# A change to a kernel

A Trainium2 kernel in raw Bass. Each change is traced through the code before it is run; then its result is given, and at the end why.

## The inputs

The reference program's inputs, by name, type and shape:

~~~text
L0_attn_x: float32 [4, 2048, 256]
L0_attn_in_proj_w: float32 [256, 768]
L0_attn_in_proj_b: float32 [768]
L0_attn_out_proj_w: float32 [256, 256]
L0_attn_out_proj_b: float32 [256]
L0_attn_freqs: float32 [2, 3]
L0_attn_mlp_w1: float32 [2, 7, 64]
L0_attn_mlp_b1: float32 [2, 64]
L0_attn_mlp_w2: float32 [2, 64, 64]
L0_attn_mlp_b2: float32 [2, 64]
L0_attn_mlp_w3: float32 [2, 64, 256]
L0_attn_mlp_b3: float32 [2, 256]
L0_attn_decay: float32 [2, 256]
L0_attn_conv_w: float32 [2, 3, 1, 256]
L0_attn_conv_b: float32 [2, 256]
L0_attn_gate_w: float32 [2, 256, 256]
L0_attn_gate_b: float32 [2, 256]
L0_ffn_fast_b: float32 [16, 16]
L0_ffn_w_fc: float32 [1024, 256]
L0_ffn_w_proj: float32 [256, 1024]
L0_ffn_u: float32 [1024, 16]
L0_ffn_v: float32 [16, 256]
L0_ffn_gate: float32 []
~~~

## The kernel

This version passes the check below. Parts that the changes do not touch are left out, as marked.

~~~python
from contextlib import ExitStack
import concourse.bass as bass
from concourse import mybir
F32 = mybir.dt.float32
F32R = mybir.dt.float32r
I32 = mybir.dt.int32
ALU = mybir.AluOpType
ACT = mybir.ActivationFunctionType
AX = mybir.AxisListType
P = 128
B, L, D = 4, 2048, 256
KT = D // P
HID, RANK = 1024, 16
HT = HID // P
ORDERS, FO, EMB = 2, 64, 3
CH = 512
TT = CH // P
CPB = L // CH
NCH = B * CPB
NA = L // P
BW = 64
SIDES = P // BW
SLOTS_V = D // SIDES
TB = CH // BW
NB = L // BW
PADDED = BW - 1 + L
NEAR = 5
MID = 2
FARS = (NB - NEAR - MID) // NEAR
MID_FROM = (NEAR - 1) * BW + 1
FAR_FROM = (NEAR + MID - 1) * BW + 1
GC = 8
PAIR = GC // SIDES // SIDES
GROUPS = ORDERS * D // GC
GPI = D // GC // (NCH // ORDERS)
ITERS = NCH // ORDERS
ROUND = 12582912.0
TWO_PI = 6.283185
LEAST_NORMAL = 1.17549435e-38
SLOTS = 4
TIME_ROW = 64
def setup_stage(nc, hbm, ident, bv_row, flag, V, GC1, Wv, Win, Wgate, eps, half, load_first, norm, weff):
    (in_w, in_b, out_b, freqs, w1, b1, w2, b2, w3, b3, decay, gate_w, fast_b, w_fc, w_proj, u, v, gate,
     filters, fc_hi, fc_lo, proj_t, scales) = hbm
    with ExitStack() as ctx:
        def sb(name, shape, dt=F32):
            return ctx.enter_context(nc.sbuf_tensor(name, shape, dt))
        def sem(name):
            return ctx.enter_context(nc.semaphore(name))
        Vf = V[:, :, :, :].rearrange("p c n a -> p (c n a)")
        Gf = GC1[:, :, :, :].rearrange("p c n a -> p (c n a)")
        hT = Vf[:, 0:4 * L].rearrange("p (w j) -> p w j", w=4)
        fc_nat = Vf[:, 8192:10240].rearrange("p (m d) -> p m d", m=HT)
# ... lines 54 to 95 left out
        ps = ctx.enter_context(nc.psum_tensor("ps_setup", [P, 8, 512], F32))
# ... lines 97 to 99 left out
        FREQ_LOADS, RANK_LOADS, FILTER_LOADS, PROJ_LOADS, TERN_LOADS = 4, 4, 11, 5, 2
# ... lines 101 to 113 left out
        ctx.enter_context(nc.allow_non_contiguous_dma(reason="a few small vectors, one value a partition"))
        block = ctx.enter_context(nc.Block())
        @block.sync
        def _(sp):
            def load(dst, src, s):
                sp.dma_start(dst, src).then_inc(s, 16)
            sp.wait_ge(zeros_ready, 1)
            for o in range(ORDERS):
                for half_ in range(2):
                    at = 32 * o + half_ * EMB
                    load(freq[at:at + EMB, :], freqs[o:o + 1, :].rearrange("o k -> k o"), freq_in)
            load(us[:, :, :], u.rearrange("(m p) r -> p m r", p=P), rank_in)
            load(vs[:, :], v, rank_in)
            load(fbT[:, :], fast_b.rearrange("i j -> j i"), rank_in)
            load(gcol[:, :], bass.AP(gate.tensor, 0, [[0, P], [1, 1]]), rank_in)
            load(dec[:, :], bass.AP(decay.tensor, 0, [[1, P], [P, ORDERS * KT]]), filter_in)
            sp.wait_ge(zeros_ready, 4)
            for o in range(ORDERS):
                load(w1s[32 * o:32 * o + 2 * EMB, o * FO:(o + 1) * FO], w1[o, 0:2 * EMB, :], filter_in)
            load(w1s[TIME_ROW:TIME_ROW + 1, :].rearrange("p (o f) -> p o f", o=ORDERS),
                 bass.AP(w1.tensor, 2 * EMB * FO, [[1, 1], [(2 * EMB + 1) * FO, ORDERS], [1, FO]]), filter_in)
            load(b1s[:, :], bass.AP(b1.tensor, 0, [[1, ORDERS * FO], [1, 1]]), filter_in)
            load(b2s[:, :], bass.AP(b2.tensor, 0, [[1, ORDERS * FO], [1, 1]]), filter_in)
            load(b3s[:, :], bass.AP(b3.tensor, 0, [[1, P], [P, ORDERS * KT]]), filter_in)
            for o in range(ORDERS):
                rows = slice(o * FO, (o + 1) * FO)
                load(w2s[rows, rows], w2[o], filter_in)
                load(w3s[rows, o, :], w3[o], filter_in)
            load(fc_nat, w_fc.rearrange("(m p) d -> p m d", p=P), tern_in)
            load(pr_nat, w_proj.rearrange("(k p) h -> p k h", p=P), tern_in)
            rows_in = in_w.rearrange("(k p) c -> p k c", p=P)
            load(win_f[:, :, :], rows_in[:, :, D:3 * D], proj_in)
            load(gw_f[:, :, :], gate_w.rearrange("o (k p) c -> p (o k) c", p=P), proj_in)
            load(Wv[:, :, :], rows_in[:, :, 0:D], proj_in)
            for side in range(SIDES):
                load(bv_row[side * BW:(side + 1) * BW, :].rearrange("p (h c) -> p h c", h=KT),
                     bass.AP(in_b.tensor, side * BW, [[0, BW], [P, KT], [1, BW]]), proj_in)
            load_first(sp)
            rows = filters.rearrange("(w p) j -> p w j", p=P)
            sp.wait_ge(pad_ready, 1)
            load(rows[:, 0:KT, L:PADDED], zpad[:, 0:KT, :], stored)
            load(rows[:, KT:2 * KT, 0:BW - 1], zpad[:, KT:2 * KT, :], stored)
            by_input = filters[0:D].rearrange("(x k l) j -> x k l j", k=KT, l=PAIR)
            by_output = filters[D:2 * D].rearrange("(k g s l) j -> k g s l j", k=KT, s=SIDES, l=PAIR)
            for w in range(4):
                sp.wait_ge(h_ready, w + 1)
                at = 0 if w < KT else BW - 1
                o, k = w // KT, w % KT
                if o == 0:
                    load(by_input[:, k, :, at:at + L], hT[:, w, :], stored)
                else:
                    for side in range(SIDES):
                        load(by_output[k, :, side, :, at:at + L], hT[side * BW:(side + 1) * BW, w, :], stored)
            sp.wait_ge(weff_hi_ready, 1)
            load(fc_hi, weff_hi[:, :, :].bitcast(F32), stored)
            sp.wait_ge(weff_lo_ready, 1)
            load(fc_lo, weff_lo[:, :, :].bitcast(F32), stored)
            sp.wait_ge(proj_ready, 1)
            load(proj_t, projT.rearrange("p (m d) -> p m d", m=HT), stored)
            sp.wait_ge(srow_ready, 1)
            load(scales, srow[0:1, :], stored)
            sp.wait_ge(stored, 16 * 12)
            sp.wait_ge(proj_in, 16 * PROJ_LOADS)
        @block.gpsimd
        def _(pool):
            pool.iota(jint, [[1, L]], base=0, channel_multiplier=0).then_inc(iota_ready, 1)
            pool.iota(prow[:, :], [[0, 1]], base=0, channel_multiplier=1).then_inc(iota_ready, 1)
            pool.memset(ident[:, :], 0.0).then_inc(ident_zero, 1)
            pool.wait_ge(ident_zero, 1)
            pool.affine_select(out=ident[:, :], in_=ident[:, :], compare_op=ALU.not_equal, fill=1.0, base=0,
                               pattern=[[-1, P]], channel_multiplier=1).then_inc(ident_ready, 1)
            pool.memset(eps[:, :], 1e-5).then_inc(eps_ready, 1)
            pool.memset(half[:, :], -0.5).then_inc(eps_ready, 1)
            pool.wait_ge(eps_ready, 2)
            rstd(pool, 0, True)
            normalise(pool, 0, 0)
        @block.vector
        def _(dve):
# ... lines 192 to 256 left out
            for k in range(KT):
                last = dve.tensor_scalar(diag[:, k, :], ident[:, :], psc[:, k:k + 1], None, ALU.mult)
            last.then_inc(diag_ready, 1)
            filter_tile(3)
# ... lines 261 to 274 left out
            link(dve.tensor_scalar(reach[:, :], reach[:, :], LEAST_NORMAL, None, ALU.is_ge))
            dve.tensor_copy(flag[:, :], reach[:, :])
        @block.scalar
        def _(act):
            act.wait_ge(uT_mm, 1)
            act.activation(uT[:, :], ps[0:RANK, 0:2, :].rearrange("p a b -> p (a b)"), ACT.Copy).then_inc(rank_ready, 1)
            act.wait_ge(m1_mm, 1)
            act.activation(m1[:, :], ps[0:RANK, 2, 0:D], ACT.Identity, scale=gcol[0:RANK, :]).then_inc(rank_ready, 1)
            act.wait_ge(t_ready, 1)
            act.activation(enc[TIME_ROW:TIME_ROW + 1, :], t[TIME_ROW:TIME_ROW + 1, :], ACT.Copy).then_inc(t_row_ready, 1)
            act.wait_ge(angle_ready, 1)
            act.activation(enc[0:TIME_ROW, :], enc[0:TIME_ROW, :], ACT.Sin, scale=TWO_PI).then_inc(enc_ready, 1)
            def window(w):
                act.activation(hT[:, w, :], t[:, ::-1] if w < KT else t, ACT.Exp, scale=ndec[:, w:w + 1]).then_inc(win_ready, 1)
            act.wait_ge(ndec_ready, 1)
            window(0)
            window(1)
            act.wait_ge(l1_mm, 1)
            act.activation(h1, lower, ACT.Gelu, bias=b1s[:, :]).then_inc(h1_ready, 1)
            act.wait_ge(proj_in, 16 * PROJ_LOADS)
            act.activation(Win[0][:, :, :], win_f[:, :, :], ACT.Copy).then_inc(hi_ready, 1)
            act.wait_ge(l2_mm, 1)
            act.activation(h2, lower, ACT.Gelu, bias=b2s[:, :]).then_inc(h2_ready, 1)
            act.activation(Wgate[0][:, :, :], gw_f[:, :, :], ACT.Copy).then_inc(hi_ready, 1)
            window(2)
            window(3)
            act.wait_ge(weff_mm, 1)
            act.activation(weff_hi[:, :, :].rearrange("p k h -> p (k h)"), upper, ACT.Copy).then_inc(weff_hi_ready, 1)
            act.wait_ge(projT_mm, 1)
            act.activation(projT, lower, ACT.Copy).then_inc(proj_ready, 1)
        @block.tensor
        def _(pe):
            pe.wait_ge(rank_in, 16 * RANK_LOADS)
            pe.wait_ge(ident_ready, 1)
            for m in range(HT):
                last = pe.transpose(ps[0:RANK, m // 4, (m % 4) * P:(m % 4 + 1) * P], us[:, m, :], ident[:, :])
            last.then_inc(uT_mm, 1)
            pe.matmul(ps[0:RANK, 2, 0:D], fbT[:, :], vs[:, :], start=True, stop=True).then_inc(m1_mm, 1)
            pe.wait_ge(rank_ready, 2)
            for m in range(HT):
                last = pe.matmul(ps[:, 4 + m // 2, (m % 2) * D:(m % 2 + 1) * D], uT[:, m * P:(m + 1) * P], m1[:, :],
                                 start=True, stop=True)
            last.then_inc(rank_mm, 1)
            pe.wait_ge(filter_in, 16 * FILTER_LOADS)
            pe.wait_ge(t_row_ready, 1)
            pe.wait_ge(enc_ready, 1)
            for j in range(4):
                last = pe.matmul(ps[:, j, :], w1s[:, :], enc[:, j * 512:j * 512 + 512], start=True, stop=True)
            last.then_inc(l1_mm, 1)
            pe.wait_ge(h1_ready, 1)
            for j in range(4):
                last = pe.matmul(ps[:, j, :], w2s[:, :], h1[:, j * 512:j * 512 + 512], start=True, stop=True)
            last.then_inc(l2_mm, 1)
            pe.wait_ge(h2_ready, 1)
            pe.wait_ge(tern_ready, 1)
            for w in range(4):
                if w >= 2:
                    pe.wait_ge(h_ready, w - 1)
                o, c = w // KT, w % KT
                for j in range(4):
                    last = pe.matmul(ps[:, 4 * (1 - w % 2) + j, :], w3s[:, o, c * P:(c + 1) * P], h2[:, j * 512:j * 512 + 512],
                                     start=True, stop=True)
                last.then_inc(l3_mm, 1)
            pe.wait_ge(h_ready, 3)
            for k in range(KT):
                for m in range(HT):
                    last = pe.transpose(ps[:, 4 + 2 * k + m // 4, (m % 4) * P:(m % 4 + 1) * P], fc_tern[:, m, k * P:(k + 1) * P], ident[:, :])
            last.then_inc(weff_mm, 1)
            pe.wait_ge(tern_ready, 2)
            pe.wait_ge(h_ready, 4)
            for m in range(HT):
                for k in range(KT):
                    last = pe.transpose(ps[:, m // 2, (m % 2) * D + k * P:(m % 2) * D + (k + 1) * P],
                                        pr_tern[:, k, m * P:(m + 1) * P], ident[:, :])
            last.then_inc(projT_mm, 1)
            pe.wait_ge(diag_ready, 1)
            pe.wait_ge(weff_lo_ready, 1)
            pe.matmul(ps[:, 4, 0:D], ones[:, :], diag[:, :, :].rearrange("p k c -> p (k c)"), start=True, stop=True).then_inc(srow_mm, 1)
            pe.wait_ge(peak_ready, 9)
            for i in range(2):
                for w in range(4):
                    last = pe.transpose(ps[0:1, 5 + i, w * P:(w + 1) * P], peaks[:, i, w:w + 1], ident[:, :])
            last.then_inc(peakT_mm, 1)
def wait_alone(eng, sem, value, passed):
    eng.wait_ge(sem, value)
    eng.sem_inc(passed, 1)
# ... lines 361 to 400 left out
def project_stage(nc, x, xnT_hbm, gc2_hbm, ident, bv_row, V, GC1, Wv, Win, Wgate, eps, xt, x_loaded, xn_ready, norm, taps, bias_in, gc2_saved, xn, xcs, load_ahead):
    with ExitStack() as ctx:
        def sb(name, shape, dt=F32):
            return ctx.enter_context(nc.sbuf_tensor(name, shape, dt))
        def sem(name):
            return ctx.enter_context(nc.semaphore(name))
# ... lines 407 to 413 left out
        pT = ctx.enter_context(nc.psum_tensor("pT", [P, KT, CH], F32))
        pn = ctx.enter_context(nc.psum_tensor("pn", [P, TB, SLOTS_V], F32))
        pc = ctx.enter_context(nc.psum_tensor("pc", [P, 4, CH], F32))
# ... lines 417 to 432 left out
        ctx.enter_context(nc.allow_non_contiguous_dma(reason="a few small vectors, one value a partition"))
# ... lines 434 to 448 left out
        def mixed(c):
            return xc_blocks[:, :, c, :] if c < KT else blocks(xc[:, c, :])
# ... lines 451 to 456 left out
        def _(sp):
            sp.sem_inc(gc2_saved, 16)
            def load_x(c, c0):
                sp.dma_start(xt[c0 % 2][:, :, :], x_tile(x, c)).then_inc(x_loaded[c0 % 2], 16)
            def step(s, s0):
                front, ahead, back = has(s0)
                if s0 + 3 < NCH:
                    wait_alone(sp, xT_mm, s + 2, sp_passed)
                    load_x(s + 3, s0 + 3)
                if ahead:
                    for part, done in ((0, xn_hi_done), (1, xn_split)):
                        wait_alone(sp, done, s + 2, sp_passed)
                        sp.dma_start(xnT_hbm[part, bass.ds(s + 1, 1)].rearrange("c p k t -> (c p) k t"),
                                     xn[part][:, :, :].bitcast(F32)).then_inc(xn_saved[part], 16)
                if s0 == NCH:
                    sp.wait_ge(xT_mm, NCH)
                    sp.wait_ge(v_mm, NCH)
                    sp.wait_ge(ctrl_mm, 4 * NCH)
                    for part in range(2):
                        sp.wait_ge(xn_saved[part], 16 * NCH)
                    load_ahead[0](sp)
                if back:
                    wait_alone(sp, gc_done, 4 * s + 4, sp_passed)
                    sp.dma_start(gc2_hbm[bass.ds(s - 1, 1)].rearrange("c p k t -> (c p) k t"), xc[:, KT:2 * KT, :]).then_inc(gc2_saved, 16)
            steps(sp, step)
        @block.gpsimd
        def _(pool):
            def step(s, s0):
                if s0 + 2 < NCH:
                    rstd(pool, s + 2)
                    normalise(pool, s + 2, s0 + 2)
            steps(pool, step)
            pool.wait_ge(gate_mm, 4 * NCH + KT)
            pool.wait_ge(xn_saved[0], 16 * NCH)
            pool.wait_ge(xn_saved[1], 16 * NCH)
            load_ahead[1](pool)
# ... lines 493 to 564 left out
        def _(act):
            act.activation(table[:, :], eps[:, 0:1], ACT.Sigmoid)
            act.wait_ge(bias_in, 16 * 11)
            def step(s, s0):
# ... lines 569 to 599 left out
                if back:
                    act.wait_ge(gc2_saved, 16 * s)
                first_tap(2)
                high(1)
# ... lines 604 to 618 left out
                if back:
# ... lines 620 to 622 left out
                    pk = (s0 - 1) % 4
                    act.activation(GC1[:, :, bass.ds(batch(act, s - 1, s0 - 1), 1), TB * pk:TB * pk + TB].rearrange("p c n a -> p c (n a)"),
                                   pn[:, :, :].rearrange("p i c -> p c i"), ACT.Copy).then_inc(gc1_stored, 1)
            steps(act, step)
        @block.tensor
        def _(pe):
# ... lines 629 to 631 left out
            def step(s, s0):
# ... lines 633 to 659 left out
                        else:
                            pe.wait_ge(gc_done, 4 * s - 4 + c + 1)
                        for k in range(KT):
                            ws = slice(co * P, (co + 1) * P)
                            last = split_mm(pe, pc[:, c, :], (Wgate[0][:, KT * o + k, ws], Wgate[1][:, KT * o + k, ws]),
                                            (xcs[o][0][:, k, :], xcs[o][1][:, k, :]), k == 0, k == KT - 1)
                        last.then_inc(gate_mm, 1)
                if back:
                    gates(0)
                if ahead:
                    pe.wait_ge(xn_ready, s + 2)
                    if s0 >= 0:
                        pe.wait_ge(xnT_done, s + 1)
                        pe.wait_ge(xn_hi_done, s + 1)
                    for k in range(KT):
                        for i in range(TT):
                            last = pe.transpose(pT[:, k, i * P:(i + 1) * P], xt[(s0 + 1) % 2][:, i, k * P:(k + 1) * P], ident[:, :])
                    last.then_inc(xT_mm, 1)
                if back:
                    gates(1)
                    pe.wait_ge(gc_done, 4 * s + KT)
                    if front:
                        pe.wait_ge(v_stored, s + 1)
                    else:
                        pe.wait_ge(gc1_stored, s)
                    for i in range(TB):
                        last = pe.transpose(pn[:, TB - 1 - i, :], xc_blocks[:, i, :, :].rearrange("p k j -> p (k j)"), ident[:, :])
                    last.then_inc(gcT_mm, 1)
            steps(pe, step)
def lags(order, A0, count):
    return BW * (NB - A0 - count) if order == 0 else BW * A0
def channels(m, g):
    return m * (GPI * PAIR) + g * PAIR
def mix_stage(nc, load_output, xf_saved, gc2_saved, x, filters, fc_hi, fc_lo, proj_t, xnT_hbm, xf_hbm, out_b, scales, flag, V, GC1, T, wfc, xm, T_loaded, w_in, xn_loaded, load_T, load_tokens):
    with ExitStack() as ctx:
        def sb(name, shape, dt=F32):
            return ctx.enter_context(nc.sbuf_tensor(name, shape, dt))
        def sem(name):
            return ctx.enter_context(nc.semaphore(name))
        wproj = sb("wproj", [P, HT, D], F32R)
        Tmid = [sb(f"Tmid{i}", [P, SIDES * PAIR, MID * BW]) for i in range(2)]
        vwin = [sb(f"vwin{i}", [P, SIDES, PAIR, B, NB]) for i in range(2)]
        srow = sb("srow", [P, D])
        xb = sb("xb", [P, TT, D])
        bo_row = sb("bo_row", [P, D])
        r = [sb(f"r{i}", [P, CH]) for i in range(2)]
        r_hi = [sb(f"r_hi{i}", [P, CH], F32R) for i in range(2)]
        r_lo = [sb(f"r_lo{i}", [P, CH], F32R) for i in range(2)]
        py = [ctx.enter_context(nc.psum_tensor(f"py{i}", [P, SIDES, 2 * PAIR, B, NB], F32)) for i in range(2)]
        pf = [ctx.enter_context(nc.psum_tensor(f"pf{i}", [P, CH], F32)) for i in range(2)]
        pp = ctx.enter_context(nc.psum_tensor("pp", [P, TT, D], F32))
        bo_in, srow_in = sem("bo_in"), sem("srow_in")
        sp_passed, pool_passed, pe_passed = sem("sp_passed"), sem("pool_passed"), sem("pe_passed")
        group_mm, window_done = sem("group_mm"), sem("window_done")
        far_loaded, far_used = sem("far_loaded"), sem("far_used")
        y_out = sem("y_out")
        mid_loaded = [sem(f"mid_loaded{i}") for i in range(2)]
        xb_loaded, xb_biased = sem("xb_loaded"), sem("xb_biased")
        scaled = sem("scaled")
        xf_ready = sem("xf_ready")
        fc_mm = sem("fc_mm")
        relu_done = sem("relu_done")
        sq_done, r_hi_done = sem("sq_done"), sem("r_hi_done")
        r_split = sem("r_split")
        proj_mm = sem("proj_mm")
        ctx.enter_context(nc.allow_non_contiguous_dma(reason="a few small vectors, one value a partition"))
        block = ctx.enter_context(nc.Block())
        Vs = V[:, :, :, :].rearrange("p (b c) n a -> p b c (n a)", b=SIDES)
        Gs = GC1[:, :, :, :].rearrange("p (b c) n a -> p b c (n a)", b=SIDES)
        def lagging(eng, order, body):
            if order == 0:
# ... lines 731 to 734 left out
        def _(sp):
            sp.sem_inc(group_mm, 2)
            for i in range(2):
                sp.sem_inc(mid_loaded[i], 16 * SIDES)
            tail = sp.value_load(flag[0:1, 0:1], min_val=0, max_val=1)
            def loads(order, far):
                def body(m, it, first):
                    for g in range(GPI):
                        G = it * GPI + g
                        def load(buf, A0, count, s):
                            load_T(sp, buf, order, channels(m, g), A0, count, s)
                        if not first or g:
                            wait_alone(sp, group_mm, G + 1, sp_passed)
                            load(T[g % 2], 0, NEAR, T_loaded[g % 2])
                        middle = sp.value_load(flag[0:1, bass.ds(G + 1, 1)], min_val=0, max_val=1)
                        with sp.If(middle > 0):
                            load(Tmid[g % 2], NEAR, MID, mid_loaded[g % 2])
                        with sp.Else():
                            wait_alone(sp, mid_loaded[g % 2], it * (GPI * 8 * SIDES) + (g // 2 + 1) * (16 * SIDES), sp_passed)
                            sp.sem_inc(mid_loaded[g % 2], 16 * SIDES)
                        if far:
                            wait_alone(sp, group_mm, G + 2, sp_passed)
                            for j in range(FARS):
                                load(T[1 - g % 2], NEAR + MID + NEAR * j, NEAR, far_loaded)
                                wait_alone(sp, far_used, G * FARS + (j + 1), sp_passed)
                lagging(sp, order, body)
            with sp.If(tail > 0):
                for order in range(ORDERS):
                    loads(order, True)
            with sp.Else():
                for order in range(ORDERS):
                    loads(order, False)
            sp.wait_ge(y_out, GROUPS // ORDERS + 2)
            sp.wait_ge(xf_saved, 16 * SLOTS)
            load_output(sp)
        @block.gpsimd
        def _(pool):
            x_tiles = x.rearrange("n (q i p) d -> (n q) p i d", i=TT, p=P)
            def load_xn(c, i):
                load_tokens(pool, c, i)
            def load_xb(it, first=False):
                if not first:
                    wait_alone(pool, xf_saved, it * 16, pool_passed)
                pool.dma_start(xb[:, :, :], x_tiles[bass.ds(it, 1)].rearrange("c p i d -> (c p) i d")).then_inc(xb_loaded, 16)
                wait_alone(pool, xb_loaded, it * 16 + 16, pool_passed)
                pool.tensor_tensor(xb[:, :, :], xb[:, :, :], bo_row[:, :].unsqueeze(1).broadcast_to([P, TT, D]), ALU.add).then_inc(xb_biased, 1)
            def save_xf(it):
                wait_alone(pool, xf_ready, it + 2, pool_passed)
                pool.dma_start(xf_hbm[bass.ds(it, 1)].rearrange("c p i d -> (c p) i d"), xb[:, :, :]).then_inc(xf_saved, 16)
            pool.dma_start(bo_row[:, :], bass.AP(out_b.tensor, 0, [[0, P], [1, D]])).then_inc(bo_in, 16)
            pool.dma_start(srow[:, :], bass.AP(scales.tensor, 0, [[0, P], [1, D]])).then_inc(srow_in, 16)
            pool.wait_ge(xn_loaded, 32)
            load_xn(1, 1)
            pool.wait_ge(bo_in, 16)
            load_xb(0, True)
            with pool.Fori(0, NCH // 2 - 1) as pair:
                for i in range(2):
                    c = pair * 2 + (1 + i)
                    wait_alone(pool, fc_mm, c * HT + HT, pool_passed)
                    wait_alone(pool, xn_loaded, c * 32 + 32, pool_passed)
                    load_xn(c + 1, i)
                    save_xf(c - 1)
                    load_xb(c)
            save_xf(NCH - 2)
            load_xb(NCH - 1)
            save_xf(NCH - 1)
        @block.vector
        def _(dve):
            dve.wait_ge(gc2_saved, 16 * NCH + 16)
            dve.sem_inc(y_out, 2)
            dve.sem_inc(r_split, 2)
            dve.wait_ge(srow_in, 16)
            def scale(it):
                dve.wait_ge(proj_mm, it * HT + HT + 2)
                dve.tensor_tensor(pp[:, :, :], pp[:, :, :], srow[:, :].unsqueeze(1).broadcast_to([P, TT, D]), ALU.mult).then_inc(scaled, 1)
            def add(it):
                dve.wait_ge(scaled, it + 1)
                dve.wait_ge(xb_biased, it + 1)
                dve.tensor_tensor(xb[:, :, :], pp[:, :, :], xb[:, :, :], ALU.add).then_inc(xf_ready, 1)
            def square(it, m):
                j = m % 2
                dve.wait_ge(relu_done, it * HT + (m + 3))
                dve.tensor_tensor(r[j][:, :], r[j][:, :], r[j][:, :], ALU.mult).then_inc(sq_done, 1)
            def low(it, m):
                j = m % 2
                dve.wait_ge(r_hi_done, it * HT + (m + 1))
                dve.tensor_tensor(r_lo[j][:, :], r[j][:, :], r_hi[j][:, :].bitcast(F32), ALU.subtract).then_inc(r_split, 1)
            def body(order, m, it, first):
                for g in range(GPI):
                    G = it * GPI + g
                    closing = g == 0 and not first
                    out = Vs[:, :, bass.ds(channels(m, g), PAIR), :]
                    y = py[g % 2][:, :, 0:PAIR, :, :].rearrange("p r l n a -> p r l (n a)")
                    dve.wait_ge(group_mm, G + 3)
                    if order == 0:
                        dve.tensor_tensor(out, y, Gs[:, :, bass.ds(channels(m, g), PAIR), :], ALU.mult).then_inc(y_out, 1)
                    else:
                        dve.tensor_copy(out, y).then_inc(y_out, 1)
                    square(it, 2 * g)
                    if closing:
                        scale(it - 1)
                    low(it, 2 * g)
                    if closing:
                        add(it - 1)
                    square(it, 2 * g + 1)
                    low(it, 2 * g + 1)
            for order in range(ORDERS):
                lagging(dve, order, lambda m, it, first: body(order, m, it, first))
            scale(NCH - 1)
            add(NCH - 1)
        @block.scalar
        def _(act):
            act.dma_start(wproj[:, :, :].bitcast(F32), proj_t).then_inc(w_in[2], 16)
            act.sem_inc(relu_done, 2)
            def window(order, m, it, g):
                G = it * GPI + g
                act.wait_ge(group_mm, G + 1)
                if order:
                    act.wait_ge(y_out, G - GROUPS // ORDERS + 3)
                act.activation(vwin[g % 2][:, :, :, :, :].rearrange("p b l n a -> p b l (n a)"),
                               Vs[:, :, bass.ds(channels(m, g), PAIR), :], ACT.Copy).then_inc(window_done, 1)
            def activate(it, m):
                uu, j = it * HT + m, m % 2
                act.wait_ge(fc_mm, uu + HT + 1)
                act.wait_ge(r_split, uu + 1)
                act.activation(r[j][:, :], pf[j][:, :], ACT.Relu).then_inc(relu_done, 1)
                act.wait_ge(sq_done, uu + 1)
                act.wait_ge(proj_mm, uu + 1)
                act.activation(r_hi[j][:, :], r[j][:, :], ACT.Copy).then_inc(r_hi_done, 1)
            def body(order, m, it, last):
                for g in range(GPI):
                    if g < GPI - 1:
                        window(order, m, it, g + 1)
                    elif not last:
                        window(order, m + 1, it + 1, 0)
                    elif order < ORDERS - 1:
                        window(order + 1, 0, it + 1, 0)
                    activate(it, 2 * g)
                    activate(it, 2 * g + 1)
            window(0, 0, 0, 0)
            for order in range(ORDERS):
                with act.Fori(0, ITERS - 1) as m:
                    body(order, m, m + ITERS * order, False)
                body(order, ITERS - 1, ITERS * order + ITERS - 1, True)
        @block.tensor
        def _(pe):
            pe.sem_inc(fc_mm, HT)
            pe.sem_inc(proj_mm, 2)
            pe.sem_inc(xf_ready, 1)
            tail = pe.value_load(flag[0:1, 0:1], min_val=0, max_val=1)
            def fc(it, m, even, passed=None):
                if m == 0:
                    pe.wait_ge(w_in[0], 16)
                    pe.wait_ge(w_in[1], 16)
                    pe.wait_ge(xn_loaded, it * 32 + 32)
                pe.wait_ge(relu_done, it * HT + (m + 1))
                ws = slice(m * P, (m + 1) * P)
                for k in range(KT):
                    tokens = [xm[:, bass.ds(even, 1), part, k, :].rearrange("p s t -> p (s t)") for part in range(2)]
                    last = split_mm(pe, pf[m % 2][:, :], (wfc[0][:, k, ws], wfc[1][:, k, ws]), tokens, k == 0, k == KT - 1)
                    if k == 0 and passed is not None:
                        last.then_inc(passed, 1)
                last.then_inc(fc_mm, 1)
            def proj(it, m, passed=None):
                pe.wait_ge(r_split, it * HT + (m + 3))
                if m == 0:
                    pe.wait_ge(w_in[2], 16)
                    pe.wait_ge(xf_ready, it + 1)
                for i in range(TT):
                    for n, part in enumerate((r_hi, r_lo)):
                        last = pe.matmul(pp[:, i, :], part[m % 2][:, i * P:(i + 1) * P], wproj[:, m, :],
                                         start=(m == 0 and n == 0 and i % 2 == 0), stop=(m == HT - 1 and n == 1),
                                         skip_group_check=True)
                        if i == n == 0 and passed is not None:
                            last.then_inc(passed, 1)
                last.then_inc(proj_mm, 1)
            def mixed(order, far):
                def body(m, it, first):
                    for g in range(GPI):
                        G = it * GPI + g
                        def conv(tile, l, A0, count):
                            for A in range(A0, A0 + count):
                                j = A - A0 if order else A0 + count - 1 - A
                                for side in range(SIDES):
                                    rows = slice(side * BW, (side + 1) * BW)
                                    for q in range(SIDES):
                                        last = pe.matmul(py[g % 2][q * BW:(q + 1) * BW, side, l, :, A:NB],
                                                         tile[rows, q * PAIR + l, j * BW:(j + 1) * BW],
                                                         vwin[g % 2][rows, q, l, :, 0:NB - A],
                                                         start=(l == 0 and A == 0), stop=True, skip_group_check=True)
                            return last
                        pe.wait_ge(y_out, G + 1)
                        pe.wait_ge(window_done, G + 1)
                        wait_alone(pe, T_loaded[g % 2], it * (GPI * 8 * SIDES) + (g // 2 + 1) * (16 * SIDES), pe_passed)
                        for l in range(PAIR):
                            conv(T[g % 2], l, 0, NEAR)
                        late = [(it, 2 * g - 2), (it, 2 * g - 1)] if g else [] if first else [(it - 1, HT - 2), (it - 1, HT - 1)]
                        if late:
                            proj(*late[0])
                        fc(it, 2 * g, m % 2)
                        middle = pe.value_load(flag[0:1, bass.ds(G + 1, 1)], min_val=0, max_val=1)
                        with pe.If(middle > 0):
                            wait_alone(pe, mid_loaded[g % 2], it * (GPI * 8 * SIDES) + (g // 2 + 2) * (16 * SIDES), pe_passed)
                            for l in range(PAIR):
                                conv(Tmid[g % 2], l, NEAR, MID)
                        for j in range(FARS if far else 0):
                            wait_alone(pe, far_loaded, G * (16 * SIDES * FARS) + 16 * SIDES * (j + 1), pe_passed)
                            for l in range(PAIR):
                                last = conv(T[1 - g % 2], l, NEAR + MID + NEAR * j, NEAR)
                            last.then_inc(far_used, 1)
                        if late:
                            proj(*late[1], group_mm)
                        fc(it, 2 * g + 1, m % 2, None if late else group_mm)
                lagging(pe, order, body)
                if order == ORDERS - 1:
                    proj(NCH - 1, HT - 2)
                    proj(NCH - 1, HT - 1)
            with pe.If(tail > 0):
                for order in range(ORDERS):
                    mixed(order, True)
            with pe.Else():
                for order in range(ORDERS):
                    mixed(order, False)
def output_stage(nc, out, load_gates, load_sum, xf_saved, ident, V, gc2, xf, wo, gc2_loaded, xf_loaded, wo_in):
    with ExitStack() as ctx:
        def sb(name, shape, dt=F32):
            return ctx.enter_context(nc.sbuf_tensor(name, shape, dt))
        def sem(name):
            return ctx.enter_context(nc.semaphore(name))
        ys = [sb(f"ys{i}", [P, TB, SLOTS_V]) for i in range(2)]
        yg = [sb(f"yg{i}", [P, KT, CH]) for i in range(2)]
        ygs = [[sb(f"yg_{part}{i}", [P, KT, CH], F32R) for part in ("hi", "lo")] for i in range(2)]
        wos = [sb("wo_hi", [P, KT, D], F32R), sb("wo_lo", [P, KT, D], F32R)]
        pT = [ctx.enter_context(nc.psum_tensor(f"pyT{i}", [P, TB, KT, BW], F32)) for i in range(2)]
        po = [ctx.enter_context(nc.psum_tensor(f"po{i}", [P, TT, D], F32)) for i in range(2)]
        sp_passed, pool_passed = sem("sp_passed"), sem("pool_passed")
        wo_hi_ready, wo_split = sem("wo_hi_ready"), sem("wo_split")
        ys_ready = sem("ys_ready")
        yT_mm = sem("yT_mm")
        yg_ready = sem("yg_ready")
        yg_hi_done, yg_split = sem("yg_hi_done"), sem("yg_split")
        out_mm = sem("out_mm")
        out_ready = sem("out_ready")
        out_saved = [sem(f"out_saved{i}") for i in range(SLOTS)]
        block = ctx.enter_context(nc.Block())
        def chunks(eng, body, lead):
            for c in range(lead):
                body(c, c)
            with eng.Fori(0, NCH // SLOTS - 1) as m:
                for j in range(SLOTS):
                    body(m * SLOTS + (lead + j), (lead + j) % SLOTS)
            for c in range(NCH - SLOTS + lead, NCH):
                body(c, c % SLOTS)
        out_tiles = out.rearrange("n (q i p) d -> (n q) p i d", i=TT, p=P)
        @block.sync
        def _(sp):
            sp.wait_ge(xf_saved, 16 * NCH)
            def gates(c, j):
                wait_alone(sp, yg_ready, c - SLOTS + 3, sp_passed)
                load_gates(sp, c, j)
            def sums(c, j):
                wait_alone(sp, out_saved[j], (c - j) * (16 // SLOTS), sp_passed)
                load_sum(sp, c, j)
            for c in (SLOTS, SLOTS + 1):
                gates(c, c % SLOTS)
            with sp.Fori(1, NCH // SLOTS - 1) as m:
                for j in range(SLOTS):
                    gates(m * SLOTS + (j + 2), (j + 2) % SLOTS)
                    sums(m * SLOTS + j, j)
            for c in range(NCH - SLOTS, NCH):
                if c + 2 < NCH:
                    gates(c + 2, (c + 2) % SLOTS)
                sums(c, c % SLOTS)
        @block.gpsimd
        def _(pool):
            with pool.Fori(0, NCH // SLOTS) as m:
                for j in range(SLOTS):
                    c = m * SLOTS + j
                    wait_alone(pool, out_ready, c + 3, pool_passed)
                    pool.dma_start(out_tiles[bass.ds(c, 1)].rearrange("c p i d -> (c p) i d"), xf[j]).then_inc(out_saved[j], 16)
            for j in range(SLOTS):
                pool.wait_ge(out_saved[j], 16 * NCH // SLOTS)
        @block.scalar
        def _(act):
            def stage(n, k):
                act.activation(ys[k % 2][:, :, :].rearrange("p i c -> p c i"),
                               V[:, :, bass.ds(n, 1), TB * k:TB * k + TB].rearrange("p c n a -> p c (n a)"),
                               ACT.Copy).then_inc(ys_ready, 1)
            def high(c, i):
                act.wait_ge(yg_ready, c + 3)
                act.wait_ge(out_mm, c + 1)
                act.activation(ygs[i][0][:, :, :], yg[i][:, :, :], ACT.Copy).then_inc(yg_hi_done, 1)
            stage(0, 0)
            stage(0, 1)
            act.wait_ge(wo_in, 16 * KT)
            act.activation(wos[0][:, :, :], wo, ACT.Copy).then_inc(wo_hi_ready, 1)
            with act.Fori(0, B - 1) as n:
                for k in range(CPB):
                    c = n * CPB + k
                    act.wait_ge(yT_mm, c + 1)
                    stage(n + (k + 2) // CPB, (k + 2) % CPB)
                    high(c, k % 2)
            for k in range(CPB):
                c = NCH - CPB + k
                if c + 2 < NCH:
                    act.wait_ge(yT_mm, c + 1)
                    stage(B - 1, k + 2)
                high(c, k % 2)
        @block.vector
        def _(dve):
            dve.sem_inc(yg_ready, 2)
            dve.sem_inc(out_ready, 2)
            dve.sem_inc(out_mm, 2)
            def blocks(rows):
                return rows.rearrange("p k (t j) -> p k t j", j=BW)
            def gated(c, j):
                dve.wait_ge(yT_mm, c + 1)
                dve.wait_ge(gc2_loaded[j], (c - j) * (16 * KT // SLOTS) + 16 * KT)
                dve.tensor_tensor(blocks(yg[j % 2][:, :, :]), pT[j % 2][:, :, :, :].rearrange("p t k j -> p k t j"), blocks(gc2[j]), ALU.mult).then_inc(yg_ready, 1)
            def low(c, j):
                i = j % 2
                dve.wait_ge(yg_hi_done, c + 1)
                dve.tensor_tensor(ygs[i][1][:, :, :], yg[i][:, :, :], ygs[i][0][:, :, :].bitcast(F32), ALU.subtract).then_inc(yg_split, 1)
            def summed(c, j):
                dve.wait_ge(out_mm, c + 3)
                dve.wait_ge(xf_loaded[j], (c - j) * (16 // SLOTS) + 16)
                dve.tensor_tensor(xf[j], po[j % 2][:, :, :], xf[j], ALU.add).then_inc(out_ready, 1)
            def body(c, j):
                gated(c, j)
                if not isinstance(c, int) or c >= 2:
                    summed(c - 2, (j + 2) % SLOTS)
                low(c, j)
                if isinstance(c, int) and c == 0:
                    dve.wait_ge(wo_hi_ready, 1)
                    dve.tensor_tensor(wos[1][:, :, :], wo, wos[0][:, :, :].bitcast(F32), ALU.subtract).then_inc(wo_split, 1)
            chunks(dve, body, 2)
            for c in (NCH - 2, NCH - 1):
                summed(c, c % SLOTS)
        @block.tensor
        def _(pe):
            def transposed(c, j):
                i = j % 2
                pe.wait_ge(ys_ready, c + 1)
                pe.wait_ge(yg_ready, c + 1)
                for t in range(TB):
                    last = pe.transpose(pT[i][:, t, :, :].rearrange("p k j -> p (k j)"), ys[i][:, t, :], ident[:, :])
                last.then_inc(yT_mm, 1)
            def projected(c, j):
                i = j % 2
                pe.wait_ge(yg_split, c + 1)
                pe.wait_ge(out_ready, c + 1)
                for t in range(TT):
                    ts = slice(t * P, (t + 1) * P)
                    for k in range(KT):
                        last = split_mm(pe, po[i][:, t, :], (ygs[i][0][:, k, ts], ygs[i][1][:, k, ts]),
                                        (wos[0][:, k, :], wos[1][:, k, :]), k == 0, k == KT - 1)
                last.then_inc(out_mm, 1)
            def body(c, j):
                transposed(c, j)
                if not isinstance(c, int) or c >= 1:
                    projected(c - 1, (j + SLOTS - 1) % SLOTS)
            transposed(0, 0)
            pe.wait_ge(wo_split, 1)
            transposed(1, 1)
            projected(0, 0)
            with pe.Fori(0, NCH // SLOTS - 1) as m:
                for j in range(SLOTS):
                    body(m * SLOTS + (2 + j), (2 + j) % SLOTS)
            for c in (NCH - 2, NCH - 1):
                body(c, c % SLOTS)
            projected(NCH - 1, (NCH - 1) % SLOTS)
def conv_ffn_kernel(nc, x, in_w, in_b, out_w, out_b, freqs, w1, b1, w2, b2, w3, b3, decay, conv_w, conv_b,
                    gate_w, gate_b, fast_b, w_fc, w_proj, u, v, gate, out):
    filters = nc.dram_tensor("filters", [ORDERS * D, PADDED], F32).ap()
    fc_hi = nc.dram_tensor("fc_hi", [P, KT, HID], F32).ap()
    fc_lo = nc.dram_tensor("fc_lo", [P, KT, HID], F32).ap()
    proj_t = nc.dram_tensor("proj_t", [P, HT, D], F32).ap()
    xnT_hbm = nc.dram_tensor("xnT_hbm", [2, NCH, P, KT, CH], F32).ap()
    gc2_hbm = nc.dram_tensor("gc2_hbm", [NCH, P, KT, CH], F32).ap()
    scales = nc.dram_tensor("scales", [1, D], F32).ap()
    xf_hbm = nc.dram_tensor("xf_hbm", [NCH, P, TT, D], F32).ap()
    with ExitStack() as ctx:
        def sb(name, shape, dt=F32):
            return ctx.enter_context(nc.sbuf_tensor(name, shape, dt))
        ident = sb("ident", [P, P])
        bv_row = sb("bv_row", [P, SLOTS_V])
        flag = sb("flag", [1, 1 + GROUPS], I32)
        eps, half = sb("eps", [P, TT]), sb("half", [P, TT])
        V = sb("V", [P, SLOTS_V, B, NB])
        GC1 = sb("GC1", [P, SLOTS_V, B, NB])
        lead = sb("lead", [P, 2 * SIDES * PAIR * NEAR * BW])
        split_a = sb("split_a", [P, 2, KT * CH], F32R)
        split_b = sb("split_b", [P, 2, KT * CH], F32R)
        xm = sb("tokens", [P, 2, 2, KT, CH], F32R)
        T = [lead[:, i * SIDES * PAIR * NEAR * BW:(i + 1) * SIDES * PAIR * NEAR * BW].rearrange("p (c j) -> p c j", c=SIDES * PAIR) for i in range(2)]
        wfc = [half_.rearrange("p (k h) -> p k h", k=KT) for half_ in (split_a[:, :, :].rearrange("p s (k c) -> p (s k c)", k=KT), split_b[:, :, :].rearrange("p s (k c) -> p (s k c)", k=KT))]
        T_loaded = [ctx.enter_context(nc.semaphore(f"T_loaded{i}")) for i in range(2)]
        w_in = [ctx.enter_context(nc.semaphore(n)) for n in ("fc_hi_in", "fc_lo_in", "down_in")]
        xn_loaded = ctx.enter_context(nc.semaphore("xn_loaded"))
        gc2_saved = ctx.enter_context(nc.semaphore("gc2_saved"))
        with ExitStack() as weights:
# ... lines 1136 to 1138 left out
            xn = [split_b[:, part, :].rearrange("p (k t) -> p k t", k=KT) for part in range(2)]
            xcs = [[xm[:, o, part, :, :] for part in range(2)] for o in range(ORDERS)]
            Wgate = [weights.enter_context(nc.sbuf_tensor(f"wgate_{part}", [P, ORDERS * KT, D], F32R)) for part in ("hi", "lo")]
            hbm = (in_w, in_b, out_b, freqs, w1, b1, w2, b2, w3, b3, decay, gate_w, fast_b, w_fc, w_proj, u, v, gate,
                   filters, fc_hi, fc_lo, proj_t, scales)
            taps = weights.enter_context(nc.sbuf_tensor("taps", [P, 4, 6], F32))
            norms = weights.enter_context(nc.sbuf_tensor("norms", [P, TT, 11], F32))
            x_loaded = [weights.enter_context(nc.semaphore(f"x_loaded{i}")) for i in range(2)]
            stat_done, aggr_done, rstd_step, xn_ready = (weights.enter_context(nc.semaphore(n)) for n in ("stat_done", "aggr_done", "rstd_step", "xn_ready"))
            dve_passed, pool_passed = (weights.enter_context(nc.semaphore(n)) for n in ("dve_norm_passed", "pool_norm_passed"))
            norm = norm_steps(xt, norms, eps, half, x_loaded, stat_done, aggr_done, rstd_step, xn_ready, dve_passed, pool_passed)
            bias_in = weights.enter_context(nc.semaphore("bias_in"))
            hankel = bass.AP(filters.tensor, 0, [[1, BW], [PADDED, ORDERS * D], [1, L]])
            def load_T(sp, buf, order, channel, A0, count, s):
                at = lags(order, A0, count)
                for side in range(SIDES):
                    row = channel * SIDES + (order * D + side * SLOTS_V)
                    sp.dma_start(buf[side * BW:(side + 1) * BW], hankel[:, bass.ds(row, SIDES * PAIR), at:at + count * BW]).then_inc(s, 16)
            def load_tokens(eng, c, i):
                for part in range(2):
                    eng.dma_start(xm[:, i, part, :, :].bitcast(F32), xnT_hbm[part, bass.ds(c, 1)].rearrange("c p k t -> (c p) k t")).then_inc(xn_loaded, 16)
            def load_leading(sp):
                load_T(sp, T[0], 0, 0, 0, NEAR, T_loaded[0])
                for i, src in enumerate((fc_hi, fc_lo)):
                    sp.dma_start(wfc[i].bitcast(F32), src).then_inc(w_in[i], 16)
            def load_first_tokens(pool):
                load_tokens(pool, 0, 0)
            def load_first(sp):
                for i in range(2):
                    sp.dma_start(xt[i][:, :, :], x_tile(x, i)).then_inc(x_loaded[i], 16)
                sp.dma_start(taps[:, :, 3], in_b[D:3 * D].rearrange("(c p) -> p c", p=P)).then_inc(bias_in, 16)
                for o in range(ORDERS):
                    cs = slice(KT * o, KT * o + KT)
                    for k in range(3):
                        sp.dma_start(taps[:, cs, k], conv_w[o, k, 0, :].rearrange("(c p) -> p c", p=P)).then_inc(bias_in, 16)
                    sp.dma_start(taps[:, cs, 4], conv_b[o, :].rearrange("(c p) -> p c", p=P)).then_inc(bias_in, 16)
                    sp.dma_start(taps[:, cs, 5], gate_b[o, :].rearrange("(c p) -> p c", p=P)).then_inc(bias_in, 16)
            setup_stage(nc, hbm, ident, bv_row, flag, V, GC1, Wv, Win, Wgate, eps, half, load_first, norm,
                        [xm[:, i, :, :, :].rearrange("p s k t -> p (s k t)").rearrange("p (k h) -> p k h", k=KT) for i in range(2)])
            project_stage(nc, x, xnT_hbm, gc2_hbm, ident, bv_row, V, GC1, Wv, Win, Wgate, eps, xt, x_loaded, xn_ready, norm, taps, bias_in, gc2_saved, xn, xcs,
                          (load_leading, load_first_tokens))
        Gf = GC1[:, :, :, :].rearrange("p c n a -> p (c n a)")
        slot = KT * CH
        gc2 = [Gf[:, j * slot:(j + 1) * slot].rearrange("p (k t) -> p k t", k=KT) for j in range(SLOTS)]
        xf = [Gf[:, (SLOTS + j) * slot:(SLOTS + j + 1) * slot].rearrange("p (i d) -> p i d", i=TT) for j in range(SLOTS)]
        wo = Gf[:, 2 * SLOTS * slot:2 * SLOTS * slot + KT * D].rearrange("p (k c) -> p k c", k=KT)
        gc2_loaded, xf_loaded = ([ctx.enter_context(nc.semaphore(f"{n}{j}")) for j in range(SLOTS)] for n in ("gc2_loaded", "xf_loaded"))
        wo_in = ctx.enter_context(nc.semaphore("wo_in"))
        xf_saved = ctx.enter_context(nc.semaphore("xf_saved"))
        def load_gates(sp, c, j):
            saved = gc2_hbm[bass.ds(c, 1)].rearrange("c (s p) k t -> (c k) p s t", s=SIDES)
            for k in range(KT):
                sp.dma_start(gc2[j][k * BW:(k + 1) * BW], saved[k]).then_inc(gc2_loaded[j], 16)
        def load_sum(sp, c, j):
            sp.dma_start(xf[j], xf_hbm[bass.ds(c, 1)].rearrange("c p i d -> (c p) i d")).then_inc(xf_loaded[j], 16)
        def load_output(sp):
            sp.wait_ge(gc2_saved, 16 * NCH + 16)
            for k in range(KT):
                sp.dma_start(wo[k * BW:(k + 1) * BW], out_w.rearrange("(k s p) c -> k p s c", k=KT, s=SIDES)[k]).then_inc(wo_in, 16)
            for j in range(SLOTS):
                load_gates(sp, j, j)
                load_sum(sp, j, j)
        mix_stage(nc, load_output, xf_saved, gc2_saved, x, filters, fc_hi, fc_lo, proj_t, xnT_hbm, xf_hbm, out_b, scales, flag, V, GC1,
                  T, wfc, xm, T_loaded, w_in, xn_loaded, load_T, load_tokens)
        output_stage(nc, out, load_gates, load_sum, xf_saved, ident, V, gc2, xf, wo, gc2_loaded, xf_loaded, wo_in)
_INS = ["attn_x", "attn_in_proj_w", "attn_in_proj_b", "attn_out_proj_w", "attn_out_proj_b", "attn_freqs",
        "attn_mlp_w1", "attn_mlp_b1", "attn_mlp_w2", "attn_mlp_b2", "attn_mlp_w3", "attn_mlp_b3", "attn_decay",
        "attn_conv_w", "attn_conv_b", "attn_gate_w", "attn_gate_b", "ffn_fast_b", "ffn_w_fc", "ffn_w_proj",
        "ffn_u", "ffn_v", "ffn_gate"]
def kernel(**inputs):
    import numpy as _np
    import concourse.bacc as _bacc
    from concourse import mybir as _mybir
    from concourse.bass_utils import run_bass_kernel_spmd as _run
    nc = _bacc.Bacc("TRN2", target_bir_lowering=False, num_devices=1)
    arrays, args = {}, []
    for name in _INS:
        a = _np.ascontiguousarray(inputs["L0_" + name])
        arrays[f"in_{name}"] = a
        args.append(nc.dram_tensor(f"in_{name}", a.shape, _mybir.dt.from_np(a.dtype), kind="ExternalInput").ap())
    args.append(nc.dram_tensor("out_0", (B, L, D), F32, kind="ExternalOutput").ap())
    conv_ffn_kernel(nc, *args)
    r = _run(nc, [arrays], core_ids=[0])
    return r.results[0]["out_0"]
~~~

## The check

Each version is built for the chip and then run in the instruction-level simulator with its race detector on. The run must end, and the outputs must be finite and agree with the reference within bounds. A version can fail by a data race, a semaphore race, a deadlock, NaN or inf, wrong values, a read of memory that it has not written, or a refusal by the build. The simulator fills memory that was never written with NaN and refuses most reads of bytes that still belong to an earlier tile. The race detector takes semaphore waits and drains, with what follows from them, as order. Queue order serves between TensorE's matmuls and transposes, except in the row-tile case below; on another engine it does not order a compute instruction's write after an earlier compute instruction's read, whatever the distance. It also counts as data races, when nothing orders them, two engines on one PSUM bank and 32-partition quadrant, reads included; two matmuls from different row tiles of one tiling mode into one bank and quadrant; and two Pool instructions in which different Q7 cores both read or both write the same 16 partitions, the cores being counted from each operand's start partition. A wait on an engine's compute instruction covers its earlier compute instructions. Most reads of SBUF or PSUM bytes last written under another tensor's name are refused, padding included.

## Change 1, to the kernel above

~~~diff
--- before.py
+++ after.py
@@ -690,7 +690,7 @@
     return BW * (NB - A0 - count) if order == 0 else BW * A0
 def channels(m, g):
     return m * (GPI * PAIR) + g * PAIR
-def mix_stage(nc, load_output, xf_saved, gc2_saved, x, filters, fc_hi, fc_lo, proj_t, xnT_hbm, xf_hbm, out_b, scales, flag, V, GC1, T, wfc, xm, T_loaded, w_in, xn_loaded, load_T, load_tokens):
+def mix_stage(nc, load_output, xf_saved, last_saved, gc2_saved, x, filters, fc_hi, fc_lo, proj_t, xnT_hbm, xf_hbm, out_b, scales, flag, V, GC1, T, wfc, xm, T_loaded, w_in, xn_loaded, load_T, load_tokens):
     with ExitStack() as ctx:
         def sb(name, shape, dt=F32):
             return ctx.enter_context(nc.sbuf_tensor(name, shape, dt))
@@ -797,7 +797,6 @@
                     load_xb(c)
             save_xf(NCH - 2)
             load_xb(NCH - 1)
-            save_xf(NCH - 1)
         @block.vector
         def _(dve):
             dve.wait_ge(gc2_saved, 16 * NCH + 16)
@@ -876,6 +875,8 @@
                 with act.Fori(0, ITERS - 1) as m:
                     body(order, m, m + ITERS * order, False)
                 body(order, ITERS - 1, ITERS * order + ITERS - 1, True)
+            act.wait_ge(xf_ready, NCH + 1)
+            act.dma_start(xf_hbm[NCH - 1], xb[:, :, :]).then_inc(last_saved, 16)
         @block.tensor
         def _(pe):
             pe.sem_inc(fc_mm, HT)
@@ -955,7 +956,7 @@
             with pe.Else():
                 for order in range(ORDERS):
                     mixed(order, False)
-def output_stage(nc, out, load_gates, load_sum, xf_saved, ident, V, gc2, xf, wo, gc2_loaded, xf_loaded, wo_in):
+def output_stage(nc, out, load_gates, load_sum, xf_saved, last_saved, ident, V, gc2, xf, wo, gc2_loaded, xf_loaded, wo_in):
     with ExitStack() as ctx:
         def sb(name, shape, dt=F32):
             return ctx.enter_context(nc.sbuf_tensor(name, shape, dt))
@@ -988,7 +989,8 @@
         out_tiles = out.rearrange("n (q i p) d -> (n q) p i d", i=TT, p=P)
         @block.sync
         def _(sp):
-            sp.wait_ge(xf_saved, 16 * NCH)
+            sp.wait_ge(xf_saved, 16 * (NCH - 1))
+            sp.wait_ge(last_saved, 16)
             def gates(c, j):
                 wait_alone(sp, yg_ready, c - SLOTS + 3, sp_passed)
                 load_gates(sp, c, j)
@@ -1184,7 +1186,7 @@
         wo = Gf[:, 2 * SLOTS * slot:2 * SLOTS * slot + KT * D].rearrange("p (k c) -> p k c", k=KT)
         gc2_loaded, xf_loaded = ([ctx.enter_context(nc.semaphore(f"{n}{j}")) for j in range(SLOTS)] for n in ("gc2_loaded", "xf_loaded"))
         wo_in = ctx.enter_context(nc.semaphore("wo_in"))
-        xf_saved = ctx.enter_context(nc.semaphore("xf_saved"))
+        xf_saved, last_saved = (ctx.enter_context(nc.semaphore(n)) for n in ("xf_saved", "last_saved"))
         def load_gates(sp, c, j):
             saved = gc2_hbm[bass.ds(c, 1)].rearrange("c (s p) k t -> (c k) p s t", s=SIDES)
             for k in range(KT):
@@ -1198,9 +1200,9 @@
             for j in range(SLOTS):
                 load_gates(sp, j, j)
                 load_sum(sp, j, j)
-        mix_stage(nc, load_output, xf_saved, gc2_saved, x, filters, fc_hi, fc_lo, proj_t, xnT_hbm, xf_hbm, out_b, scales, flag, V, GC1,
+        mix_stage(nc, load_output, xf_saved, last_saved, gc2_saved, x, filters, fc_hi, fc_lo, proj_t, xnT_hbm, xf_hbm, out_b, scales, flag, V, GC1,
                   T, wfc, xm, T_loaded, w_in, xn_loaded, load_T, load_tokens)
-        output_stage(nc, out, load_gates, load_sum, xf_saved, ident, V, gc2, xf, wo, gc2_loaded, xf_loaded, wo_in)
+        output_stage(nc, out, load_gates, load_sum, xf_saved, last_saved, ident, V, gc2, xf, wo, gc2_loaded, xf_loaded, wo_in)
 _INS = ["attn_x", "attn_in_proj_w", "attn_in_proj_b", "attn_out_proj_w", "attn_out_proj_b", "attn_freqs",
         "attn_mlp_w1", "attn_mlp_b1", "attn_mlp_w2", "attn_mlp_b2", "attn_mlp_w3", "attn_mlp_b3", "attn_decay",
         "attn_conv_w", "attn_conv_b", "attn_gate_w", "attn_gate_b", "ffn_fast_b", "ffn_w_fc", "ffn_w_proj",
~~~

### Trace

1. The hunks in order.
   - `mix_stage` gains a parameter `last_saved`.
   - Pool loses the closing `save_xf(NCH - 1)`, which held a `wait_alone` on `xf_ready` and a DMA from `xb` with `xf_saved` +16.
   - ScalarE gains, after both orders, `act.wait_ge(xf_ready, NCH + 1)` and a DMA from `xb` to `xf_hbm[NCH - 1]` with `last_saved` +16.
   - `output_stage` gains the parameter. Its sync wait on `xf_saved` drops from 16*16 = 256 to 240, and a wait on `last_saved` of 16 is added.
   - `conv_ffn_kernel` makes the semaphore in the outer context, and both calls pass it.

2. Sizes. NCH = 4*(2048/512) = 16, TT = 4, D = 256, PAIR = 8//2//2 = 2, NB = 32, TB = 8, SLOTS_V = 128. `xf_hbm[15]` is [128, 4, 256] in F32, the same shape and dtype as `xb[:, :, :]`. A plain SBUF to DRAM copy without cast or transpose is legal on the ScalarE queue, which already issues the `wproj` load. The operands hold.

3. Can ScalarE read `xb` too early? `xf_ready` gets 1 from `pe.sem_inc(xf_ready, 1)` and 1 from each `add(it)`, for it = 0..15. The total is 17, and `NCH + 1` is 17. The old save waited for `it + 2` = 17 too. At 17 every add has completed, `add(15)` among them, so `xb` holds chunk 15. Closed by that count.

4. Could the ScalarE wait hang? `add(15)` needs `scaled` 16, `xb_biased` 16 and, before it, `scale(15)` with `proj_mm` at 15*8 + 8 + 2 = 130. The last two `proj` calls on TensorE need `r_split`, from the DVE's `low`, whose `r_hi_done` comes from `activate`. ScalarE has issued every `activate` before the new wait. `xb_biased` 16 comes from Pool's `load_xb(NCH - 1)`, which waits for `xf_saved` 15*16 = 240. That is reached by `save_xf(14)`, still present. No cycle.

5. The remaining waits on `xf_saved`. Saves 0..14 give 240. The mix stage's sync waits for 64; Pool's largest wait is 240; output's sync now waits for 240. All can be met. `last_saved` has one producer of 16 and one waiter, so no other increment can meet that wait.

6. Is the DRAM row ordered? `load_sum` for chunk 15 comes from the output stage's sync stream, after `sp.wait_ge(last_saved, 16)`. The early loads in `load_output` take chunks 0..3 only, after `xf_saved` 64. The write of row 15 is therefore complete before its read.

7. The source buffer remains. `xb` belongs to the mix stage's context, and its DMA is issued at the very end. Which later tensor takes those bytes, and what waits for the read? Both stages allocate after the same outer tensors, with the weights context closed, so offsets can be counted from one base, taking allocation in order.
   - Mix: `wproj` 8*256*4 = 8192 B, 0..8192. `Tmid` 2 x 4*128*4 = 2048 B each, to 12288. `vwin` 2 x 2*2*4*32*4 = 2048 B each, to 16384. `srow` 1024 B, to 17408. `xb` 4*256*4 = 4096 B, 17408..21504.
   - Output: `ys` 2 x 8*128*4 = 4096 B each, to 8192. `yg` 2 x 4096 B, to 16384. `yg_hi0` 16384..20480. `yg_lo0` 20480..24576.
   - So `yg_hi0` covers bytes 17408..20480 of `xb`, and `yg_lo0` covers the last 1024.

8. When is `yg_hi0` first written? By `high(0, 0)` on ScalarE: `act.wait_ge(yg_ready, c + 3)` = 3 and `act.wait_ge(out_mm, c + 1)` = 1. `out_mm` starts with 2 from the DVE's `sem_inc`. `yg_ready` has 2 the same way, and the third comes from `gated(0, 0)`, which waits for `yT_mm` 1 and `gc2_loaded[0]` 32. `yT_mm` comes from `transposed(0, 0)` after `ys_ready`, and `gc2_loaded[0]` from `load_gates(sp, 0, 0)`, issued inside the mix stage. ScalarE also waits for `wo_in`, again from `load_output`. None of these follows `last_saved`. The only wait on it is in the sync stream, whose later loads are of chunks 4 and on, which `high(0, 0)` does not need.

9. Does issuing the DMA on the same ScalarE queue help? No. The DMA engines do the reading after the sequencer has issued it, and the Trainium skill's DMA page says the dependable order is the completion semaphore. By the check's own rule, queue order on ScalarE does not put a write after an earlier read.

10. Does the end of the `Block` wait for it? The Trainium skill does not say. The code answers in part for hardware-queue DMAs. The last `gc2_hbm` store of the project stage, issued from sync out of `xc`, crosses the stage end, and the mix stage opens with `dve.wait_ge(gc2_saved, 16 * NCH + 16)` before `y_out` and `r_split` are released. Loads such as `load_leading` and `load_output` are likewise sent ahead of a stage end and waited for by semaphore afterwards. This reads as a stage end that does not retire such DMAs.

11. The earlier version had the same byte overlap with Pool's last save, and no printed wait on `xf_saved` before `high(0, 0)`, yet it passes. Either the stage end covers Pool's software-generated DMAs in some way, or the layout differs from step 7. With the first, moving the DMA to ScalarE loses the cover; with the second, the change is harmless. The printed lines cannot settle it fully. `low(0, 0)` on the DVE, writing `yg_lo0`, has the same exposure, since it waits only on `yg_hi_done`.

12. Weighing. Counts, shapes, progress and the DRAM row all hold. The one open place is the read of `xb` by the ScalarE DMA against the write of `yg_hi0`, with no chain of waits from `last_saved` to `high(0, 0)`. A race detector that goes by ordering would report it whatever the timing. The forecast is a data race, with the doubt that an unseen stage-end drain also covers this queue.

Verdict before the run: it fails with a data race (chance of passing: 27 in 100).

### Result

The version failed with a data race.

~~~text
RaceCondition: Single-core race (core 0)
WRITE(yg_hi0) without proper synchronization with prior op READ(xb) that updates last_saved to 16, but this WRITE only waited on last_saved >= 0. The prior op is SDMA packets on HWDGE queue of Activation (qActDynamicHW) engines 0,1,2,3,4,5,6,7,8,9,10,11,12,13,14,15 (#1 on engine 0).
Prior Instruction I-5669 : ACT DMACopy wait:S[xf_ready]>=17 out=[dt.float32@xf_hbm_set+1966080:[[1024, 128], [1, 1024]]] in=[dt.float32@xb_set:[[1024, 128], [1, 1024]]] queue=qActDynamicHW mode=Copy oob_is_err=True cce_op=AluOpType.bypass single_packet=False ant_dge_precooked=True  update:S[last_saved]+=16
Current Instruction I-11548 : ACT Activation wait:S[out_mm]>=R[Activation_tmp_11532] out=[dt.float32r@yg_hi0_set:[[1024, 128], [1, 1024]]] in=[dt.float32@yg0_set:[[1024, 128], [1, 1024]], 0, 1, 0] func=ActivationFunctionType.Copy  update:S[yg_hi_done]++1
~~~

## Trying a fix

Step 8 found it. `high(0, 0)` writes `yg_hi0`, yet ScalarE has waited for `last_saved` >= 0, not 16, so the queued DMA may still be reading `xb`. ScalarE needs that wait before its first `high`; `low(0, 0)`, writing `yg_lo0`, then follows through `yg_hi_done`.

~~~diff
--- before.py
+++ after.py
@@ -1029,4 +1029,5 @@
             stage(0, 0)
             stage(0, 1)
+            act.wait_ge(last_saved, 16)
             act.wait_ge(wo_in, 16 * KT)
             act.activation(wos[0][:, :, :], wo, ACT.Copy).then_inc(wo_hi_ready, 1)
~~~

The new wait stands before every `high`, so `yg_hi0` is written only after the whole read of `xb`, and `yg_lo0` after `yg_hi_done`. By step 7's offsets no other output tensor meets `xb`. The DMA was issued earlier on ScalarE and needs nothing from the output stage, so the wait ends. Its only increment is 16, and sync's wait asks the same. The remaining doubt is a layout detail or a second hidden fault. Chance of passing: 92 in 100.

The patched version passed the check.

The run confirms that the wait on ScalarE removes the reported race and that no second fault shows; the patched version was not run on a chip. It cures the fault and keeps the save on ScalarE's queue. It orders slightly more than needed: the copy into `wos[0]`, which shares no byte with `xb`, waits too, so the wait could stand just before the `Fori`. No other place needs mending.

## Why change 1 failed

The deciding rule is on the Trainium skill's DMA page: placing work on the same queue does not stand in for completion, and only the full completion count shows that a DMA has finished. In the passing kernel Pool's `save_xf(NCH - 1)` read `xb` with no printed wait before `high(0, 0)`; the stage end likely covered it. On a chip nothing orders the ScalarE pair either, and chunk 15 could be saved with overwritten bytes.

The trace in hindsight. The forecast was right. Steps 8 and 9 decided it, and both hold. The offsets of step 7 recount as given, and the message's two tensors bear out the overlap, which settles the doubt of step 11 about the layout. Step 10 rested on an inference about the stage end; the result bears it out for the Activation queue. What covered Pool's last save stays unseen. The exposure of `yg_lo0`, named in step 11, needs no wait of its own in the patched version, since `low` waits on `yg_hi_done`.

To carry over. When a DMA can still be in flight at the end of a stage, find which tensors of the next stage reuse its source bytes. Check that every compute instruction that writes those bytes is ordered after the DMA's full completion count, by its own wait or through other waits, unless the stage end covers that DMA's queue, as it likely did for Pool's; checking only the reader of its destination is not enough.
